# A change to a kernel

A Trainium2 kernel in raw Bass. Each change is traced through the code before it is run; then its result is given, and at the end why.

## The inputs

The reference program's inputs, by name, type and shape:

~~~text
x: float32 [32, 32, 512]
ctx_1024: float32 [32, 257, 512]
mask_1x1xSxS2_ff0: float32 [1, 1, 32, 257]
L0_xattn_Wq: float32 [512, 512]
L0_xattn_bq: float32 [512]
L0_xattn_Wk: float32 [512, 512]
L0_xattn_bk: float32 [512]
L0_xattn_Wv: float32 [512, 512]
L0_xattn_bv: float32 [512]
L0_xattn_Wo: float32 [512, 512]
L0_xattn_bo: float32 [512]
L0_attn_Wqkv: float32 [1536, 512]
L0_attn_bqkv: float32 [1536]
L0_attn_Wproj: float32 [512, 512]
L0_attn_bproj: float32 [512]
L0_attn_qn_w: float32 [32]
L0_attn_kn_w: float32 [32]
L0_ffn_mix_kernel: float32 [3, 512]
L0_ffn_W1: float32 [9, 512, 128]
L0_ffn_b1: float32 [9, 128]
L0_ffn_W2: float32 [9, 128, 512]
L0_ffn_b2: float32 [9, 512]
L0_ffn_Wo1: float32 [512, 128]
L0_ffn_bo1: float32 [128]
L0_ffn_Wo2: float32 [128, 9]
L0_ffn_bo2: float32 [9]
L0_ffn_gamma: float32 [512]
L0_ffn_beta: float32 [512]
~~~

## The kernel

This version passes the check below. Parts that the changes do not touch are left out, as marked.

~~~python
import numpy as np
import concourse.bass as bass
from concourse import mybir
from contextlib import ExitStack
F32 = mybir.dt.float32
F32R = mybir.dt.float32r
I32 = mybir.dt.int32
ALU = mybir.AluOpType
ACT = mybir.ActivationFunctionType
AX = mybir.AxisListType
P = 128
D = 512
H, HD = 16, 32
B, S = 32, 32
T = B * S
NT = T // P
# ... lines 17 to 20 left out
E = 9
# ... lines 22 to 26 left out
def need(eng, sem, value):
    if isinstance(value, (int, np.integer)) and value <= 0:
        return
    eng.wait_ge(sem, value)
class Chain:
    def __init__(self, eng, sem, start=0):
        self.eng, self.sem, self.start, self.k = eng, sem, start, 0
# ... lines 34 to 41 left out
        ch.link(eng.scalar_tensor_tensor(out=t, in0=y, scalar=-0.5, in1=y, op0=ALU.mult, op1=ALU.mult))
        ch.link(eng.tensor_tensor(t, t, v, ALU.mult))
        ch.link(eng.scalar_tensor_tensor(out=y, in0=t, scalar=1.5, in1=y, op0=ALU.add, op1=ALU.mult))
def build(nc, io, out):
    ctx = ExitStack()
    with ctx:
        def sb(name, shape, dt=F32, c=ctx):
            return c.enter_context(nc.sbuf_tensor(name, shape, dt))
        def sem(name, c=ctx):
            return c.enter_context(nc.semaphore(name))
        x_nat = sb("x_nat", [P, NT, D])
        ident = sb("ident", [P, P])
        raw = sb("raw", [P, 2, CT * D])
# ... lines 55 to 62 left out
        with ExitStack() as attention:
            W_both = sb("W_both", [P, 2, 5, CT * D], F32R, attention)
            W_hi, W_lo = W_both[:, 0], W_both[:, 1]
            cross_attention(nc, io, x_nat, ident, O_T, raw, W_hi, W_lo, bv, bo, o_b, o_first, w_in, whi, wlo, seen)
        experts = sb("experts", [P, 2, 5, CT * D])
        self_attention_and_experts(nc, io, out, x_nat, ident, O_T, raw, W_both, experts, bv, bo, o_b, first_pair, w_in, whi, wlo, seen)
def three(eng, out, a_hi, a_lo, b_hi, b_lo, first, last):
    eng.matmul(out, a_hi, b_hi, start=first, stop=False)
    eng.matmul(out, a_lo, b_hi, start=False, stop=False)
    return eng.matmul(out, a_hi, b_lo, start=False, stop=last)
def cross_attention(nc, io, x_nat, ident, O_T, raw, W_hi, W_lo, bv, bo, o_b, o_first, w_in, whi, wlo, seen):
    with ExitStack() as ctx:
# ... lines 75 to 78 left out
        def sem(name):
            return ctx.enter_context(nc.semaphore(name))
# ... lines 81 to 130 left out
        wk_raw = raw[:, 1, :].rearrange("p (c n) -> p c n", c=CT)
# ... lines 132 to 137 left out
        dt_made, pb_done, ot_made, tr_done, pt_act, pt_dve, pv_done, o_out = (
            sem(n) for n in ("dt_made", "pb_done", "ot_made", "tr_done", "pt_act", "pt_dve", "pv_done", "o_out"))
# ... lines 140 to 142 left out
        def _(eng):
            for i, half in enumerate((slice(0, CT * D // 2), slice(CT * D // 2, CT * D))):
                eng.dma_start(raw[:, 1, half], io["wk"][:, half]).then_inc(wk_in[i], 16)
                eng.dma_start(p_flat[:, half], io["ctx"][0][:, half]).then_inc(ctx_in[0] if i else ctx0_in, 16)
            eng.dma_start(x_nat[:, 0:4, :], io["x"][:, 0:4, :]).then_inc(x_in[0], 16)
            eng.dma_start(bq[:, :], io["bq"]).then_inc(bias_in, 16)
            eng.dma_start(bk[:, :], io["bk"]).then_inc(bias_in, 16)
            eng.dma_start(m_flat[:, 0:CT * D], io["wv"]).then_inc(wv_in, 16)
            eng.dma_start(raw[:, 0, :], io["wq"]).then_inc(wq_in, 16)
            eng.dma_start(x_nat[:, 4:NT, :], io["x"][:, 4:NT, :]).then_inc(x_in[1], 16)
            eng.dma_start(tail[:, :, :], io["tail"]).then_inc(small_in, 16)
            for g in range(CT):
                strip, of_strip = bv[g * HD:(g + 1) * HD, :], io["bv"].rearrange("(r d) g -> g d r", d=HD)[g]
                eng.dma_start(strip, of_strip, allow_slow_non_contiguous=True).then_inc(small_in, 16)
            eng.dma_start(bo[:, :], row_on_all(io["bo"])).then_inc(small_in, 16)
            for h in range(4):
                eng.dma_start(mask[h * S:(h + 1) * S, :], io["mask"]).then_inc(small_in, 16)
            eng.wait_ge(wk_lo_made, 2)
            eng.dma_start(raw[:, 1, :], io["ctx"][1]).then_inc(ctx_in[1], 16)
            eng.wait_ge(wq_lo_made, 1)
            with eng.Fori(1, NT) as i:
                for p in range(2):
                    n = 2 * i + p
                    eng.wait_ge(ctx_lo, n - 1)
                    eng.dma_start(raw[:, p, :], io["ctx"][n]).then_inc(ctx_in[p], 16)
            eng.wait_ge(ctx_lo, NPAIR - 1)
            for g in range(CT):
                strip = raw[g * HD:(g + 1) * HD, 0, :].rearrange("p (r n) -> p r n", r=CT)
                of_strip = io["w5"][0].rearrange("(r d) (g n) -> g d r n", d=HD, g=CT)[g]
                eng.dma_start(strip, of_strip).then_inc(wo_in, 16)
            eng.wait_ge(ctx_lo, NPAIR)
            eng.dma_start(raw[:, 1, :], io["w5"][1]).then_inc(w_in[1], 16)
            for p in range(2):
                eng.wait_ge(wlo, p + 1)
                eng.dma_start(raw[:, p, :], io["w5"][2 + p]).then_inc(w_in[p], 16)
        @block.gpsimd
        def _(eng):
# ... lines 180 to 184 left out
            def pair(n):
                if isinstance(n, int) and n == 0:
                    eng.wait_ge(tailT_out, 2)
                for j in range(2):
                    b = 2 * n + j
                    need(eng, s_done, 4 * (b - 1))
                    eng.tensor_copy(q_b[j][:, :, :], Q_T[:, :, bass.ds(b * S, S)]).then_inc(qb_made, 1)
                    eng.tensor_copy(K[:, :, j, SM:SK], kt32[:, :, bass.ds(b, 1)]).then_inc(k_tail, 1)
            def with_bv(n):
                cols = bass.ds(2 * n * S, 2 * S)
# ... lines 195 to 198 left out
            def with_bo(t):
                x_t = x_nat[:, bass.ds(t, 1), :]
# ... lines 201 to 220 left out
        def _(eng):
# ... lines 222 to 286 left out
            def scores(n, j):
# ... lines 288 to 299 left out
                for k in range(4):
                    for r in range(4):
                        g, rows = (r + k) % CT, slice(r * HD, (r + 1) * HD)
                        mm = eng.matmul(sc[r][g * S:(g + 1) * S, 0:SK], q_b[j][rows, g, :], K[rows, g, j, :], start=True, stop=True)
# ... lines 304 to 320 left out
            def weighted_sum(n, j):
# ... lines 322 to 334 left out
                mm.then_inc(pv_done, 1)
# ... lines 336 to 387 left out
        def _(eng):
# ... lines 389 to 406 left out
            def ctx_split(n, p, i):
# ... lines 408 to 411 left out
                split_hi(c_hi[p][:, :, :], raw[:, p, :].rearrange("p (c n) -> p c n", c=CT)).then_inc(ctx_hi, 1)
            def weight_split(i, used):
# ... lines 414 to 418 left out
                split_hi(W_hi[:, i, :], raw[:, i, :]).then_inc(whi, 1)
# ... lines 420 to 425 left out
            def v_evac(n, t):
                eng.wait_ge(kv_done, 8 * n + 5 + t)
                if t == 0:
                    need(eng, pv_done, 2 * n)
# ... lines 430 to 438 left out
            def pt_evac(n, j):
                b = 2 * n + j
                eng.wait_ge(tr_done, b + 1)
                need(eng, pv_done, b - 1)
                eng.activation(P_T[:, j, 0, :], tp[:, 0, :], ACT.Copy).then_inc(pt_act, 1)
            def first_pair():
# ... lines 445 to 457 left out
                split_hi(wq_hi, raw[:, 0, :].rearrange("p (c n) -> p c n", c=CT)).then_inc(wq_hi_made, 1)
# ... lines 459 to 514 left out
        def _(eng):
# ... lines 516 to 524 left out
            def layer_norm_stats(hf):
                eng.wait_ge(x_in[hf], 16)
                ts = slice(4 * hf, 4 * hf + 4)
                for t in range(4 * hf, 4 * hf + 4):
                    eng.bn_stats(stats[:, t, :], x_nat[:, t, :]).then_inc(dve_step, 1)
# ... lines 530 to 538 left out
            def z_make(t):
                need(eng, zT_done, t - 1)
                eng.tensor_scalar(z[:, t % 2, :], x_nat[:, t, :], mv[:, t, 0:1], rstd[:, t:t + 1],
# ... lines 542 to 553 left out
            def ctx_split(n, p):
                eng.wait_ge(ctx_hi, n + 1)
                split_lo(c_lo[p][:, :, :], raw[:, p, :].rearrange("p (c n) -> p c n", c=CT), c_hi[p][:, :, :]).then_inc(ctx_lo, 1)
            def weight_split(i):
                eng.wait_ge(whi, i + 1)
                split_lo(W_lo[:, i, :], raw[:, i, :], W_hi[:, i, :]).then_inc(wlo, 1)
# ... lines 560 to 579 left out
            def pt_evac(n, j):
                b = 2 * n + j
                eng.wait_ge(tr_done, b + 1)
                need(eng, pv_done, b - 1)
# ... lines 584 to 586 left out
                eng.tensor_tensor(otail[:, j, :, :], pb[:, 0:P].rearrange("p (g s) -> p g s", g=CT),
                                  vt[:, :, bass.ds(b, 1)].broadcast_to([P, CT, S]), ALU.mult).then_inc(ot_made, 1)
            def o_evac(n, j):
                b = 2 * n + j
                eng.wait_ge(pv_done, b + 1)
                eng.wait_ge(ot_made, b + 1)
                eng.tensor_tensor(O_T[:, :, bass.ds(b * S, S)], context_of[j].rearrange("p (g s) -> p g s", g=CT),
                                  otail[:, j, :, :], ALU.add).then_inc(o_out, 1)
            def first_pair():
# ... lines 596 to 619 left out
                split_lo(wq_lo, raw[:, 0, :].rearrange("p (c n) -> p c n", c=CT), wq_hi).then_inc(wq_lo_made, 1)
# ... lines 621 to 661 left out
def row_on_all(v):
    return v.unsqueeze(0).broadcast_to([P, v.shape[0]])
# ... lines 664 to 666 left out
def self_attention_and_experts(nc, io, out, x_nat, ident, O_T, raw, W_both, experts, bv, bo, o_b, first_pair, w_in, whi, wlo, seen):
    with ExitStack() as ctx:
# ... lines 669 to 672 left out
        def sem(name):
            return ctx.enter_context(nc.semaphore(name))
# ... lines 675 to 677 left out
        w1_all, w2_all = (experts[:, i].rearrange("p i n -> p (i n)") for i in range(2))
        bqkv, bproj = sb("bqkv", [P, 3, D]), sb("bproj", [P, D])
# ... lines 680 to 707 left out
        wo_done, x1_made, z2_made, x1b_made, z2T_done, z2hi_made, z2lo_made = (
            sem(n) for n in ("wo_done", "x1_made", "z2_made", "x1b_made", "z2T_done", "z2hi_made", "z2lo_made"))
        qkv_done, qk_out, v_out, sq_made, qkT_done, qT_out, kT_out = (
            sem(n) for n in ("qkv_done", "qk_out", "v_out2", "sq_made", "qkT_done", "qT_out", "kT_out"))
        s_done, shifted, e_made, eT_made, pv_done, o2hi_made, o2lo_made = (
# ... lines 713 to 715 left out
        NS = NT + E - 1
# ... lines 717 to 721 left out
        wo2, bo1, bo2 = sb("wo2", [P, E]), sb("bo1", [P, 1]), sb("bo2", [P, E])
        mixw = sb("mixw", [P, 3, CT])
        xm = sb("xm", [P, 2, NH * D])
        rank = sb("rank", [P, E])
        gs, key, top = sb("gs", [P, NH, E]), sb("key", [P, NH, E]), sb("top", [P, NH])
        choice = sb("choice", [P, NT, E])
        ones, above, iota = sb("ones", [P, P]), sb("above", [P, P]), sb("iota", [P, P])
        block_rows, first_row, token = sb("block_rows", [P, NB]), sb("first_row", [P, 1]), sb("token", [P, NT])
        weight_at, expert_of = sb("weight_at", [P, 2]), sb("expert_of", [P, KB])
        chosen, in_all = sb("chosen", [P, NT, E]), sb("in_all", [P, E, BLK])
        place, within, of_block = sb("place", [P, NT]), sb("within", [P, NT]), sb("of_block", [P, NT])
        place_i = sb("place_i", [P, NT], I32)
        whole = sb("whole", [P, P], I32)
        row_marks = sq.rearrange("p (t n) -> p t n", t=NT)
        block_marks = qk_qT[:, 0:NT * NB].rearrange("p (t n) -> p t n", t=NT)
        tokens_T, used, first_slot = sb("tokens_T", [NB, P]), sb("used", [NB, 1]), sb("first_slot", [NB, 1])
        listed = sb("listed", [NB, NS])
        to_slot, from_slot, none = sb("to_slot", [P, NS], I32), sb("from_slot", [P, NS], I32), sb("none", [P, NS])
        at = sb("at", [1, 2 * NS], I32)
        of_slot = sb("of_slot", [KB, NS], F32R)
        b1_raw, biases = sb("b1_raw", [KB, P]), sb("biases", [KB, P + D], F32R)
        total, mean, squares = sb("total", [P, NS]), sb("mean", [P, NS]), sb("squares", [P, NS])
        root_in, root, ln_eps = sb("root_in", [P, NS]), sb("root", [P, NS]), sb("ln_eps", [P, 1])
        variance_made = sem("variance_made")
        def th_of(g):
            at = (D, 0, 2 * P, 3 * P)[g]
            return bqkv[:, 0:2, :].rearrange("p a n -> p (a n)")[:, at:at + (GROUPS[g][1] - GROUPS[g][0]) * P]
        gamma, beta = bproj[:, :], bo[:, :]
        g_raw = raw[:, 0, 3 * D:].rearrange("p (c n) -> p c n", c=CT)
        b2_raw = raw[0:KB, 1, 3 * D:]
# ... lines 752 to 762 stand in the diff
            return xm[:, 1, k % NH * D:(k % NH + 1) * D]
        def x_T(k):
            return (e, e_T)[k % 2]
        def h_rows(k):
            return z3s[:, k % 2 * P:(k % 2 + 1) * P]
        def h_T(k):
            return z3s[:, (2 + k % 2) * P:(3 + k % 2) * P]
        lists = (pw[0], pt[0], pw[0], pt[0])
        places = (pw[0], pt[0], pw[0])
        found = pw[0]
        map_bank, census_bank = pa[:, 2, :], pw[1]
        def last_bank(c):
            return pw[1] if c < 2 else pt[1]
        def rows_bank(u):
            return pa[:, (0, 1, 3)[u % 3], :]
        def xT_bank(k):
            return pt[(k + 1) % 2][:, :]
        def h_bank(k):
            return (pw[0][:, 0:P], pa[:, 0, 0:P])[k % 2]
        def hT_bank(k):
            return (pw[1][:, 0:P], pa[:, 1, 0:P])[k % 2]
# ... lines 784 to 790 stand in the diff
                "mix_made g_done th_made gs_done choice_made step3 pos_done places_made placed_made map_done "
                "counted found_pe found_dve rowsT_done rows_out").split())
        (xT_done, xT_out, h_done, h_out, hT_done, hT_out, y_done, mean_made, squares_made,
         root_made, fin, last_mixed) = (
# ... lines 795 to 801 stand in the diff
        USED, LISTED, GATHER, WEIGHTS, SCATTER = 1, 2, 3, 4, 5
        def steps(eng, body):
            for it in range(3):
                body(it)
            with eng.Fori(3, NT - LEAD) as i:
                body(i)
            for it in range(NT - LEAD, NT):
                body(it)
        def wo_bank(t):
            if isinstance(t, int) and t <= LEAD + 2:
                return (pw[0][:, :], pw[1][:, :], pa[:, 0, :], pa[:, 1, :], pa[:, 2, :])[t]
            return pw[0][:, :]
        def o_halves(t):
            if isinstance(t, int) and t <= LEAD + 1:
                cols = slice(t * P, (t + 1) * P)
                return o_first if t == 0 else (w_hi[4][:, :, cols], w_lo[4][:, :, cols])
            return o_hi[:, :, :], o_lo[:, :, :]
        def k_bank(it):
            return pt[1] if isinstance(it, int) and it == 1 else pw[0]
        def has(it, lag):
            return not isinstance(it, int) or 0 <= it - lag < NT
        block = ctx.enter_context(nc.Block())
        @block.sync
        def _(eng):
            eng.dma_start(qk_w[:, :], io["qk_w"]).then_inc(small_in, 16)
            eng.dma_start(mixw[:, :, :].rearrange("p a c -> p (a c)"), io["mixw"]).then_inc(small_in, 16)
            for name, dst in (("bqkv", bqkv[:, :, :].rearrange("p a n -> p (a n)")), ("bproj", bproj[:, :]), ("beta", beta)):
                eng.dma_start(dst, row_on_all(io[name])).then_inc(small_in, 16)
            eng.wait_ge(wlo, 3)
            eng.dma_start(raw[:, 0, :], io["w5"][4]).then_inc(w_in[0], 16)
            eng.wait_ge(wlo, 4)
            eng.wait_ge(wp_lo, 1)
            eng.dma_start(g_raw, io["wo1"].rearrange("p (c n) -> p c n", c=CT)).then_inc(ex_in, 16)
            for name, dst in (("wo2", wo2[:, :]), ("bo1", bo1[:, :])):
                eng.dma_start(dst, io[name]).then_inc(ex_in, 16)
            for r in (slice(0, E), slice(32, KB)):
# ... lines 838 to 847 stand in the diff
                eng.wait_ge(z3_made, u + 2)
                eng.dma_start(at_rows(u, 1), z3s[:, :]).then_inc(z_stored, 16)
            def x_rows(u):
                eng.wait_ge(xb_made, u + 1)
                eng.dma_start(at_rows(u, 2), x_nat[:, u, :]).then_inc(rows_in, 16)
            def m_rows(u):
                eng.wait_ge(rows_out, u + 1)
                eng.dma_start(at_rows(u, 0), mixed_rows(u)).then_inc(rows_in, 16)
            eng.sem_inc(z_stored, 16)
            for u in range(5):
                z_rows(u)
                if u:
                    x_rows(u - 1)
            eng.wait_ge(wo_done, NT)
            load(0)
# ... lines 863 to 875 stand in the diff
                m_rows(u)
            x_rows(6)
# ... lines 878 to 883 stand in the diff
                o_t = O_T[:, :, bass.ds(t * P, P)]
                hi, lo = o_halves(t)
                eng.wait_ge(ohi_made, t)
                eng.sem_inc(pool_seen, 1)
                eng.tensor_tensor(lo, o_t, hi.bitcast(F32), ALU.subtract).then_inc(olo_made, 1)
            own = Chain(eng, pool_step)
            def inverse_deviation(k, shift_made):
                one = slice(k, k + 1)
                own.link(eng.tensor_scalar(var_eps[:, one], mv[:, k, 1:2], LN_EPS, 1.0, ALU.add, ALU.mult))
                own.link(eng.tensor_tensor(rstd[:, one], var_eps[:, one], power[:, one], ALU.pow))
                eng.tensor_scalar(shift[:, one], mv[:, k, 0:1], rstd[:, one], -1.0, ALU.mult, ALU.mult).then_inc(shift_made, 1)
            def norm1(t):
                eng.wait_ge(st1_made, t + 1)
                need(eng, z2_made, t)
                eng.sem_inc(pool_seen, 1)
                inverse_deviation(0, shift1_made)
            def norm3(u):
                eng.wait_ge(st3_made, u + 1)
                eng.wait_ge(z3_made, u + 1)
                eng.sem_inc(pool_seen, 1)
                inverse_deviation(1, shift3_made)
            def head_norm(i, u):
                heads = slice(i * H, (i + 1) * H)
                eng.wait_ge(ms_made[i], u + 1)
                eng.sem_inc(pool_seen, 1)
                own.link(eng.tensor_scalar(ms_eps[:, heads], ms[:, heads], 1.0 / HD, RMS_EPS, ALU.mult, ALU.add))
                need(eng, norm_made[i], u)
                eng.sem_inc(pool_seen, 1)
                eng.tensor_tensor(rms[:, heads], ms_eps[:, heads], power[:, heads], ALU.pow).then_inc(rms_made[i], 1)
            def with_bproj(t):
                x_t = x_nat[:, bass.ds(t, 1), :]
                eng.wait_ge(z2_made, t + 1)
                eng.sem_inc(pool_seen, 1)
                eng.tensor_tensor(x_t, x_t, bproj[:, :].unsqueeze(1), ALU.add).then_inc(x1b_made, 1)
            def with_beta(u):
                x_u = x_nat[:, u, :]
# ... lines 920 to 922 left out
            def make_tables():
# ... lines 924 to 940 left out
                assert ch.k == TABLES
            def mix(u):
                z = O_T[:, :, bass.ds(u * P, P)].rearrange("p c (b s) -> p c b s", s=S)
# ... lines 944 to 972 left out
                    head_norm(0, it - 1)
                if has(it, 4):
                    with_beta(it - 4)
            own.link(eng.memset(power[:, :], -0.5))
            eng.sem_inc(mix_made, 1)
            eng.sem_inc(shift3_made, 1)
            cols = slice(T - 2 * S, T)
            eng.tensor_tensor(O_T[:, :, cols], O_T[:, :, cols], bv[:, :].unsqueeze(2).broadcast_to([P, CT, 2 * S]),
                              ALU.add).then_inc(ov_last, 1)
            for t in range(2, LEAD + 2):
                o_rest(t)
            norm1(0)
            eng.wait_ge(small_in, 5 * 16)
            for it in range(1, NT):
                body(it)
                if it == 2:
                    make_tables()
            head_norm(1, NT - 2)
            norm3(NT - 3)
            mix(NT - 4)
            head_norm(0, NT - 1)
            head_norm(1, NT - 1)
            mix(NT - 3)
            norm3(NT - 2)
            with_bproj(NT - 1)
            with_beta(NT - 4)
            with_beta(NT - 3)
            mix(NT - 2)
            norm3(NT - 1)
            with_beta(NT - 2)
# ... lines 1003 to 1011 stand in the diff
                eng.tensor_tensor(root[:, one], root_in[:, one], power[:, 0:1], ALU.pow).then_inc(root_made, 1)
            def scatter(k):
                eng.wait_ge(fin, k + 1)
                if k == 0:
                    eng.wait_ge(found_dve, SCATTER)
                eng.indirect_dma_start(out_rows, bass.IndirectOffsetOnAxis(from_slot[:, k:k + 1], 0), result(k), None,
                                       bounds_check=T - 1, oob_is_err=False).then_inc(stored[k % NH], 16)
# ... lines 1019 to 1032 stand in the diff
        @block.tensor
        def _(eng):
            def project(out, hi, lo, i):
                for c in range(CT):
                    mm = three(eng, out, hi[:, c, :], lo[:, c, :], w_hi[i][:, c, :], w_lo[i][:, c, :], c == 0, c == CT - 1)
                return mm
            eng.sem_inc(z3T_done, 1)
            def z2_transposes(t):
                eng.wait_ge(z2_made, t + 1)
                need(eng, qT_out, t - 1)
                if not has(t, 2):
                    need(eng, z2lo_made, t)
                for c in range(CT):
                    mm = eng.transpose(pt[0][:, c * P:(c + 1) * P], z2[:, c * P:(c + 1) * P], ident[:, :])
                mm.then_inc(z2T_done, 1)
            def wo_proj(t):
                if isinstance(t, int) and t == 0:
                    eng.wait_ge(wlo, 1)
                elif isinstance(t, int) and t == 1:
                    eng.wait_ge(olo1_made, 1)
                else:
                    eng.wait_ge(olo_made, t - 1)
                if has(t, LEAD + 3):
                    eng.wait_ge(qk_out, 2 * (t - LEAD - 1))
                project(wo_bank(t), *o_halves(t), 0).then_inc(wo_done, 1)
            def out_proj(it):
                u = it - 3
                eng.wait_ge(o2lo_made, u + 1)
                if has(it, 2):
                    eng.wait_ge(v_out, u + 2)
                else:
                    eng.wait_ge(x2_made, u)
                project(pw[1][:, :], o2_hi, o2_lo, 4).then_inc(proj_done, 1)
            def qk_transposes(it):
                u = it - 2
                need(eng, z2lo_made, u + 2 if has(it, 1) else u + 1)
                for i in range(2):
# ... lines 1070 to 1074 left out
                    mm.then_inc(qkT_done, 1)
            def qkv(it, i):
# ... lines 1077 to 1101 left out
                project(bank[:, :], z2_hi, z2_lo, i + 1).then_inc(qkv_done, 1)
            def scores(it):
# ... lines 1104 to 1110 left out
                for g in range(CT):
                    for b in range(4):
                        for r in range(4):
                            rows, cols = slice(r * HD, (r + 1) * HD), slice(b * S, (b + 1) * S)
                            mm = eng.matmul(pa[cols, r, g * S:(g + 1) * S], q_T[rows, g, cols], k_T[rows, g, cols],
                                            start=True, stop=True)
                mm.then_inc(s_done, 1)
            def weighted_sum(it):
# ... lines 1119 to 1128 left out
                mm.then_inc(pv_done, 1)
# ... lines 1130 to 1178 left out
            def gate(g, cs=range(CT)):
                a, b = GROUPS[g]
                if g == 0 and 0 in cs:
                    eng.wait_ge(ex_in, 8 * 16)
# ... lines 1183 to 1193 left out
            def gate_scores(g):
                a, b = GROUPS[g]
                eng.wait_ge(th_made, g + 1)
                for i in range(b - a):
                    to = lists[g][:, i * E:(i + 1) * E]
                    mm = eng.matmul(to, th_of(g)[:, i * P:(i + 1) * P], wo2[:, :], start=True, stop=True)
                mm.then_inc(gs_done, 1)
            def positions(q):
# ... lines 1202 to 1204 left out
                to = places[q][:, 0:(b - a) * E]
                eng.wait_ge(choice_made, q + 1 if q < 2 else len(GROUPS))
                eng.wait_ge(counted, b - 1)
                eng.matmul(to, above[:, :], choice[:, a:b, :].rearrange("p t e -> p (t e)"), start=True, stop=False)
                eng.matmul(to, ones[:, :], chosen[:, a:b, :].rearrange("p t e -> p (t e)"), start=False,
                           stop=True).then_inc(pos_done, 1)
            def map_tiles(q):
                a, b = PLACED[q]
                eng.wait_ge(placed_made, q + 1)
                if q == 0:
                    eng.wait_ge(o2lo_made, NT)
                for t in range(a, b):
                    mm = eng.matmul(map_bank[0:NB, 0:P], block_marks[:, t, :], row_marks[:, t, :], start=t == 0, stop=t == NT - 1)
                mm.then_inc(map_done, 1)
            def rows_transposes(u):
                for c in range(CT):
                    mixed_rows_made(u, c)
                if u == 0:
                    eng.wait_ge(o2lo_made, NT)
                need(eng, rows_out, u - 2)
                for c in range(CT):
                    mm = eng.transpose(rows_bank(u)[:, c * P:(c + 1) * P], O_T[:, c, u * P:(u + 1) * P], ident[:, :])
                mm.then_inc(rowsT_done, 1)
            def census():
                eng.wait_ge(counted, NT)
                eng.matmul(census_bank[0:NB, 0:1], in_all[:, :, :].rearrange("p e k -> p (e k)"), ones[:, 0:1],
                           start=True, stop=True).then_inc(found_pe, 1)
            def ranks():
                eng.wait_ge(found_dve, USED)
                eng.matmul(census_bank[0:NB, 0:1], above[0:NB, 0:NB], used[:, :], start=True, stop=True).then_inc(found_pe, 1)
            def slot_lists():
                eng.wait_ge(places_made, len(PLACED))
                eng.wait_ge(rows_out, NT + 1)
                eng.wait_ge(found_dve, LISTED)
                eng.matmul(found[:, 0:NS], tokens_T[:, :], listed[:, :], start=True, stop=True)
                for i in range(2):
# ... lines 1241 to 1251 stand in the diff
                    mm = eng.transpose(xT_bank(k)[:, c * P:(c + 1) * P], x[:, c * P:(c + 1) * P], ident[:, :])
                mm.then_inc(xT_done, 1)
            def hidden(k):
                if k == 0:
                    eng.wait_ge(found_dve, SCATTER)
                w_at = eng.value_load(at[0:1, NS + k:NS + k + 1], min_val=0, max_val=2 * 3 * D + 2 * P)
                eng.wait_ge(xT_out, k + 1)
                need(eng, h_out, k - 1)
                eng.matmul(h_bank(k), of_slot[:, k:k + 1].broadcast_to([KB, P]), biases[:, 0:P], start=True, stop=False)
                for c in range(CT):
                    mm = eng.matmul(h_bank(k), x_T(k)[:, c * P:(c + 1) * P], w1_all[:, bass.ds(w_at + c * 3 * P, P)],
                                    start=False, stop=c == CT - 1)
                mm.then_inc(h_done, 1)
            def h_transpose(k):
                eng.wait_ge(h_out, k + 1)
                need(eng, hT_out, k - 1)
                eng.transpose(hT_bank(k), h_rows(k), ident[:, :]).then_inc(hT_done, 1)
            def outputs(k):
                w_at = eng.value_load(at[0:1, k:k + 1], min_val=0, max_val=(E - 1) * D)
                eng.wait_ge(hT_out, k + 1)
                need(eng, mean_made, k - 1)
                eng.matmul(y_bank(k), of_slot[:, k:k + 1].broadcast_to([KB, P]), biases[:, P:P + D], start=True, stop=False)
                eng.matmul(y_bank(k), h_T(k), w2_all[:, bass.ds(w_at, D)], start=False, stop=True).then_inc(y_done, 1)
            steps(eng, body)
            out_proj(NT)
            qk_transposes(NT)
            qkv(NT, 0)
            scores(NT)
            qkv(NT, 1)
            qkv(NT, 2)
            weighted_sum(NT)
# ... lines 1283 to 1319 left out
            for k in range(1, NS):
# ... lines 1321 to 1323 left out
                if k + 1 < NS and k > 1:
# ... lines 1325 to 1329 left out
            h_transpose(NS - 1)
            outputs(NS - 1)
        @block.scalar
        def _(eng):
            eng.sem_inc(parts_made, 1)
            eng.sem_inc(z3_made, 1)
            def weight_split(i):
# ... lines 1337 to 1339 left out
                eng.activation(w_hi[i][:, :, :], raw[:, i % 2, :].rearrange("p (c n) -> p c n", c=CT),
                               ACT.Copy).then_inc(whi, 1)
            def o_split(t):
                if not (isinstance(t, int) and t <= LEAD + 2):
                    eng.wait_ge(wo_done, t)
                eng.activation(o_halves(t)[0], O_T[:, :, bass.ds(t * P, P)], ACT.Copy).then_inc(ohi_made, 1)
            def z2_make(it):
                need(eng, z2T_done, it)
                eng.wait_ge(shift1_made, it + 1)
                eng.activation(z2[:, :].unsqueeze(1), x_nat[:, bass.ds(it, 1), :], ACT.Identity, bias=shift[:, 0:1],
                               scale=rstd[:, 0:1]).then_inc(z2_made, 1)
            def z3_make(it):
# ... lines 1352 to 1355 left out
                eng.activation(z3s[:, :].unsqueeze(1), x_nat[:, bass.ds(u, 1), :], ACT.Identity, bias=shift[:, 1:2],
                               scale=rstd[:, 1:2]).then_inc(z3_made, 1)
            def qk_evac(it):
                u = it - 2
                eng.wait_ge(qkT_done, 2 * u + 1)
# ... lines 1361 to 1363 left out
                eng.wait_ge(qkT_done, 2 * u + 2)
# ... lines 1365 to 1374 left out
            def o2_split(it):
                u = it - 2
                eng.wait_ge(pv_done, u + 1)
# ... lines 1378 to 1380 left out
            def mix_parts(it, some=(1, 0, 2)):
# ... lines 1382 to 1384 left out
                for a in some:
                    dst = (o_b, O_T, mixed)[a]
                    for c in range(CT):
                        to = dst[:, c, bass.ds(u * P, P)] if a == 1 else dst[:, c, :]
                        eng.activation(to, pt[1][:, c * P:(c + 1) * P], ACT.Copy,
                                       scale=mixw[:, a, c:c + 1]).then_inc(parts_made, 1)
            def body(it):
# ... lines 1392 to 1417 left out
                need(eng, qkv_done, 3 * it)
# ... lines 1419 to 1421 left out
            def mix_end():
# ... lines 1423 to 1425 left out
                for c, a, to in (*((c, 1, O_T[:, c, u * P:(u + 1) * P]) for c in range(CT)), (last, 0, o_b[:, last, :]),
                                 (last, 2, mixed[:, last, :])):
                    eng.activation(to, last_bank(c)[:, c * P:(c + 1) * P], ACT.Copy, scale=mixw[:, a, c:c + 1]).then_inc(parts_made, 1)
# ... lines 1429 to 1493 left out
            for k in range(1, NS):
                hT_evac(k - 1)
                if k + 1 < NS and k > 1:
# ... lines 1497 to 1502 left out
            hT_evac(NS - 1)
            deviations(NS - 2)
            deviations(NS - 1)
        @block.vector
        def _(eng):
            count = {"at": 0}
            def weight_split(i):
                eng.wait_ge(whi, i + 1)
                eng.tensor_tensor(w_lo[i][:, :, :], raw[:, i % 2, :].rearrange("p (c n) -> p c n", c=CT),
# ... lines 1512 to 1516 left out
            def take_x1(t):
                x_t = x_nat[:, bass.ds(t, 1), :]
# ... lines 1519 to 1521 left out
            def x1_stats(it, ch):
                eng.wait_ge(x1_made, it + 1)
                eng.sem_inc(dve_seen, 1)
                ch.link(eng.bn_stats(stats[:, 0, :], x_nat[:, bass.ds(it, 1), :]))
# ... lines 1526 to 1528 left out
            def take_x2(it):
                u = it - 3
                x_u = x_nat[:, bass.ds(u, 1), :]
                eng.wait_ge(x1b_made, u + 1)
# ... lines 1533 to 1535 left out
            def x2_stats(it, ch):
# ... lines 1537 to 1539 left out
                ch.link(eng.bn_stats(stats[:, 1, :], x_nat[:, bass.ds(u, 1), :]))
# ... lines 1541 to 1543 left out
            def q_evac(it):
                eng.wait_ge(qkv_done, 3 * (it - 1) + 1)
                need(eng, qkT_done, 2 * (it - 1))
                eng.tensor_tensor(qk[:, 0, :], pw[0][:, :], bqkv[:, 0, :], ALU.add).then_inc(qk_out, 1)
            def k_evac(it):
                eng.wait_ge(qkv_done, 3 * (it - 1) + 2)
                eng.tensor_tensor(qk[:, 1, :], k_bank(it)[:, :], bqkv[:, 1, :], ALU.add).then_inc(qk_out, 1)
            def v_evac(it):
                eng.wait_ge(qkv_done, 3 * it)
                need(eng, pv_done, it - 1)
                eng.tensor_tensor(v, pw[1][:, :], bqkv[:, 2, :], ALU.add).then_inc(v_out, 1)
# ... lines 1555 to 1574 left out
            def probabilities(it, ch):
# ... lines 1576 to 1581 left out
                need(eng, pv_done, u)
# ... lines 1583 to 1590 left out
            def body(it):
# ... lines 1592 to 1615 left out
                if isinstance(it, int) and it == 1:
                    eng.wait_ge(whi, 5)
                    eng.tensor_tensor(w_lo[4], raw[:, 0, :].rearrange("p (c n) -> p c n", c=CT), w_hi[4].bitcast(F32),
# ... lines 1619 to 1647 left out
                if whole:
                    assert ch.k == PER_STEP
# ... lines 1650 to 1653 left out
            def split_biases():
                hi, lo = slice(0, E), slice(32, KB)
                eng.wait_ge(ex_in, 8 * 16)
# ... lines 1657 to 1672 left out
            def choose(g):
# ... lines 1674 to 1693 left out
                for t in range(a, b):
                    need(eng, counted, t)
                    to, this, before = chosen[:, (t + 1) % NT, :], key[:, t - a, :], chosen[:, t, :]
                    if t == NT - 1:
                        to = in_all[:, :, :]
                        this, before = (x.unsqueeze(2).broadcast_to([P, E, BLK]) for x in (this, before))
                    eng.scalar_tensor_tensor(out=to, in0=this, scalar=top[:, t - a:t - a + 1],
# ... lines 1701 to 1715 left out
            def mark_places(q):
                a, b = PLACED[q]
                for marks, of, all_, size in ((block_marks, of_block, block_rows, NB), (row_marks, within, iota, P)):
                    eng_bc = [P, b - a, size]
                    ch3.link(eng.tensor_tensor(marks[:, a:b, :], all_[:, :].unsqueeze(1).broadcast_to(eng_bc),
                                               of[:, a:b].unsqueeze(2).broadcast_to(eng_bc), ALU.is_equal))
# ... lines 1722 to 1724 left out
                u = NT - 1
                left, right = slice(0, S - 1), slice(1, S)
                for c in range(CT - 1):
                    z3T = last_bank(c)[:, c * P:(c + 1) * P].rearrange("p (b s) -> p b s", s=S)
                    x = O_T[:, c, u * P:(u + 1) * P].rearrange("p (b s) -> p b s", s=S)
                    eng.wait_ge(parts_made, 3 * CT * u + 1 + (CT + 2 if c >= 2 else 2))
                    ch3.link(eng.scalar_tensor_tensor(out=x[:, :, right], in0=z3T[:, :, left], scalar=mixw[:, 0, c:c + 1],
                                                      in1=x[:, :, right], op0=ALU.mult, op1=ALU.add))
                    eng.scalar_tensor_tensor(out=x[:, :, left], in0=z3T[:, :, right], scalar=mixw[:, 2, c:c + 1],
                                             in1=x[:, :, left], op0=ALU.mult, op1=ALU.add).then_inc(last_mixed, 1)
            def find_blocks():
                eng.wait_ge(found_pe, CENSUS)
                eng.tensor_tensor(used[:, :], census_bank[0:NB, 0:1], first_row[0:NB, :], ALU.is_gt).then_inc(found_dve, 1)
            def list_blocks():
                eng.wait_ge(found_pe, RANKS)
                ch3.link(eng.tensor_copy(first_slot[:, :], census_bank[0:NB, 0:1]))
                eng.tensor_scalar(listed[:, :], iota[0:NB, 0:NS], first_slot[:, :], used[:, :], ALU.is_equal,
                                  ALU.mult).then_inc(found_dve, 1)
            def list_tokens():
                tokens = found[:, 0:NS]
                eng.wait_ge(found_pe, SLOTS)
                eng.tensor_scalar(to_slot[:, :], tokens, 1.0, 0.0, ALU.subtract, ALU.max).then_inc(found_dve, 1)
                ch3.link(eng.tensor_copy(at[:, :], found[0:1, NS:3 * NS]))
                eng.tensor_copy(of_slot[:, :], found[0:KB, 3 * NS:4 * NS]).then_inc(found_dve, 1)
                ch3.link(eng.tensor_scalar(none[:, :], tokens, 0.0, float(T + 1), ALU.is_equal, ALU.mult))
                eng.scalar_tensor_tensor(out=from_slot[:, :], in0=tokens, scalar=-1.0, in1=none[:, :], op0=ALU.add,
                                         op1=ALU.add).then_inc(found_dve, 1)
            def residual(k):
                one = slice(k, k + 1)
                eng.wait_ge(y_done, k + 1)
                ch3.link(eng.tensor_tensor_reduce(slot(k, 1), y_bank(k), slot(k, 1), 1.0, 0.0, ALU.add, ALU.add, total[:, one]))
# ... lines 1756 to 1762 stand in the diff
                                                  op0=ALU.add, op1=ALU.mult))
            def finish(k):
                eng.wait_ge(root_made, k + 1)
                eng.scalar_tensor_tensor(out=result(k), in0=result(k), scalar=root[:, k:k + 1], in1=slot(k, 2),
                                         op0=ALU.mult, op1=ALU.add).then_inc(fin, 1)
            for it in range(NT):
                body(it)
                if it == 4:
                    split_biases()
                if it == 5:
                    weight_offsets()
            ch = Chain(eng, step, count["at"])
            head_norm(NT - 2, 1)
            take_x2(NT)
            x2_stats(NT, ch)
            q_evac(NT)
            shift_scores(NT, ch)
            mean_squares(NT, 0)
            probabilities(NT, ch)
            k_evac(NT)
            head_norm(NT - 1, 0)
            mean_squares(NT, 1)
            v_evac(NT)
            o2_split(NT)
            head_norm(NT - 1, 1)
            take_x2(NT + 1)
            x2_stats(NT + 1, ch)
            shift_scores(NT + 1, ch)
            probabilities(NT + 1, ch)
            choose(0)
            o2_split(NT + 1)
# ... lines 1794 to 1808 left out
            for k in range(NS - 1):
# ... lines 1810 to 1813 left out
            residual(NS - 1)
            finish(NS - 2)
            centre(NS - 1)
            finish(NS - 1)
def kernel(**inputs):
# ... lines 1819 to 1822 left out
    def rows(w):
# ... lines 1824 to 1827 left out
    laid = {
# ... lines 1829 to 1832 left out
        "wq": rows(a["L0_xattn_Wq"].T), "wk": rows(a["L0_xattn_Wk"].T), "wv": rows(a["L0_xattn_Wv"].T),
        "w5": np.stack([rows(w) for w in [a["L0_xattn_Wo"].T, *np.split(a["L0_attn_Wqkv"].T, 3, axis=1), a["L0_attn_Wproj"].T]]),
        "bo": a["L0_xattn_bo"], "bqkv": a["L0_attn_bqkv"], "bproj": a["L0_attn_bproj"],
        "qk_w": np.stack([np.tile(a["L0_attn_qn_w"], P // HD), np.tile(a["L0_attn_kn_w"], P // HD)], axis=1),
        "w1": np.stack([rows(w.transpose(1, 0, 2).reshape(D, -1)) for w in np.split(a["L0_ffn_W1"], 3)]),
        "w2": np.stack([w.transpose(1, 0, 2).reshape(DM, -1) for w in np.split(a["L0_ffn_W2"], 3)]),
        "wo1": rows(a["L0_ffn_Wo1"]), "wo2": a["L0_ffn_Wo2"],
        "b1": a["L0_ffn_b1"].T, "bo1": a["L0_ffn_bo1"].reshape(DM, 1), "b2": a["L0_ffn_b2"], "bo2": a["L0_ffn_bo2"],
        "mixw": a["L0_ffn_mix_kernel"].reshape(3, CT, P).transpose(2, 0, 1).reshape(P, 3 * CT),
        "gamma": a["L0_ffn_gamma"], "beta": a["L0_ffn_beta"],
# ... lines 1843 to 1845 left out
    io = {k: nc.dram_tensor(k + "_dram", v.shape, mybir.dt.from_np(v.dtype), kind="ExternalInput").ap() for k, v in laid.items()}
    out = nc.dram_tensor("out_dram", (NT, P, D), F32, kind="ExternalOutput").ap()
    build(nc, io, out)
    r = run_bass_kernel_spmd(nc, [{k + "_dram": v for k, v in laid.items()}], core_ids=[0])
    return r.results[0]["out_dram"].reshape(B, S, D)
~~~

## The check

Each version is built for the chip and then run in the instruction-level simulator with its race detector on. The run must end, and the outputs must be finite and agree with the reference within bounds. A version can fail by a data race, a semaphore race, a deadlock, NaN or inf, wrong values, a read of memory that it has not written, or a refusal by the build. The simulator fills memory that was never written with NaN and refuses most reads of bytes that still belong to an earlier tile. The race detector takes semaphore waits and drains, with what follows from them, as order. Queue order serves between TensorE's matmuls and transposes, except in the row-tile case below; on another engine it does not order a compute instruction's write after an earlier compute instruction's read, whatever the distance. It also counts as data races, when nothing orders them, two engines on one PSUM bank and 32-partition quadrant, reads included; two matmuls from different row tiles of one tiling mode into one bank and quadrant; and two Pool instructions in which different Q7 cores both read or both write the same 16 partitions, the cores being counted from each operand's start partition. A wait on an engine's compute instruction covers its earlier compute instructions. Most reads of SBUF or PSUM bytes last written under another tensor's name are refused, padding included.

## Change 1, to the kernel above

~~~diff
--- before.py
+++ after.py
@@ -752,11 +752,15 @@
         rows = nc.dram_tensor("rows", (T, 3 * D), F32).ap()
         out_rows = out.rearrange("t p d -> (t p) d")
         O_flat = O_T[:, :, :].rearrange("p c t -> p (c t)")
+        x_flat = x_nat[:, :, :].rearrange("p t d -> p (t d)")
         slots = [sq_v[:, :], qk_qT[:, :], xm[:, 0, 0:3 * D], O_flat[:, 0:3 * D], O_flat[:, 3 * D:6 * D],
-                 raw[:, 0, 0:3 * D], raw[:, 1, 0:3 * D]]
-        RING = len(slots)
+                 raw[:, 0, 0:3 * D], raw[:, 1, 0:3 * D], x_flat[:, 0:3 * D], x_flat[:, 3 * D:6 * D],
+                 bqkv[:, :, :].rearrange("p a n -> p (a n)"),
+                 *(w[:, (3 + i) * 3 * D:(4 + i) * 3 * D] for w in (w1_all, w2_all) for i in range(3))]
+        AHEAD = 10
+        assert len(slots) == NS
         def slot(k, part):
-            return slots[k % RING][:, part * D:(part + 1) * D]
+            return slots[k][:, part * D:(part + 1) * D]
         def mixed_rows(u):
             return xm[:, u // NH, u % NH * D:(u % NH + 1) * D]
         def result(k):
@@ -784,7 +788,7 @@
         def y_bank(k):
             return pa[:, 2 + k % 2, :]
         tables, z_stored, xb_made, rows_in = sem("tables"), sem("z_stored"), sem("xb_made"), sem("rows_in")
-        ex_in, exw_in = sem("ex_in"), sem("exw_in")
+        ex_in, exw_in, gamma_in = sem("ex_in"), sem("exw_in"), sem("gamma_in")
         (mix_made, g_done, th_made, gs_done, choice_made, step3, pos_done, places_made, placed_made, map_done,
          counted, found_pe, found_dve, rowsT_done, rows_out) = (
             sem("x_" + n) for n in (
@@ -795,7 +799,7 @@
             sem("s_" + n) for n in (
                 "xT_done xT_out h_done h_out hT_done hT_out y_done mean_made squares_made "
                 "root_made fin last_mixed").split())
-        slot_in = [sem(f"slot_in{i}") for i in range(RING)]
+        slot_in = [sem(f"slot_in{i}") for i in range(8)]
         stored = [sem(f"stored{i}") for i in range(NH)]
         TABLES = 18
         CENSUS, RANKS, SLOTS = 1, 2, 3
@@ -838,10 +842,11 @@
                 eng.dma_start(b2_raw[r, :], io["b2"]).then_inc(ex_in, 16)
                 eng.dma_start(b1_raw[r, :], io["b1"].rearrange("m e -> e m"), allow_slow_non_contiguous=True).then_inc(ex_in, 16)
             eng.dma_start(bo2[:, :], row_on_all(io["bo2"])).then_inc(ex_in, 16)
-            def load(i):
+            def load(i, layers=(0, 1)):
                 n = 3 * D
-                eng.dma_start(w1_all[:, i * n:(i + 1) * n], io["w1"][i]).then_inc(exw_in, 16)
-                eng.dma_start(w2_all[:, i * n:(i + 1) * n], io["w2"][i]).then_inc(exw_in, 16)
+                for layer in layers:
+                    to, of = (w1_all, w2_all)[layer], io[("w1", "w2")[layer]]
+                    eng.dma_start(to[:, i * n:(i + 1) * n], of[i]).then_inc(exw_in, 16)
             def at_rows(u, part):
                 return rows[u * P:(u + 1) * P, part * D:(part + 1) * D]
             def z_rows(u):
@@ -863,13 +868,13 @@
             z_rows(5)
             eng.wait_ge(qkv_done, 3 * NT - 2)
             load(1)
-            eng.wait_ge(qkv_done, 3 * NT - 1)
-            load(2)
             x_rows(4)
+            eng.wait_ge(qkT_done, 2 * NT)
+            load(2, (0,))
             x_rows(5)
-            eng.wait_ge(x1b_made, NT)
-            eng.dma_start(gamma, row_on_all(io["gamma"])).then_inc(exw_in, 16)
             z_rows(6)
+            eng.wait_ge(pv_done, NT)
+            load(2, (1,))
             m_rows(0)
             z_rows(7)
             for u in range(1, 5):
@@ -878,6 +883,8 @@
             x_rows(7)
             for u in range(5, NT):
                 m_rows(u)
+            eng.wait_ge(x1b_made, NT)
+            eng.dma_start(gamma, row_on_all(io["gamma"])).then_inc(gamma_in, 16)
         @block.gpsimd
         def _(eng):
             def o_rest(t):
@@ -1003,9 +1010,8 @@
             mix_end()
             with_beta(NT - 1)
             def gather(k):
-                need(eng, fin, k - RING + 1)
-                eng.indirect_dma_start(slots[k % RING], None, rows,
-                                       bass.IndirectOffsetOnAxis(to_slot[:, k:k + 1], 0)).then_inc(slot_in[k % RING], 16)
+                eng.indirect_dma_start(slots[k], None, rows,
+                                       bass.IndirectOffsetOnAxis(to_slot[:, k:k + 1], 0)).then_inc(slot_in[k % len(slot_in)], 16)
             def make_root(k):
                 one = slice(k, k + 1)
                 eng.wait_ge(variance_made, k + 1)
@@ -1019,14 +1025,14 @@
             eng.wait_ge(rows_in, 2 * NT * 16)
             eng.wait_ge(z_stored, (NT + 1) * 16)
             eng.wait_ge(found_dve, GATHER)
-            for k in range(RING):
+            for k in range(AHEAD):
                 gather(k)
             for k in range(NS):
                 make_root(k)
                 if k:
                     scatter(k - 1)
-                    if k + RING - 1 < NS:
-                        gather(k + RING - 1)
+                if k + AHEAD < NS:
+                    gather(k + AHEAD)
             scatter(NS - 1)
             for i in range(NH):
                 eng.wait_ge(stored[i], len(range(i, NS, NH)) * 16)
@@ -1241,11 +1247,11 @@
                     eng.matmul(found[0:1, (1 + i) * NS:(2 + i) * NS], weight_at[0:NB, i:i + 1], listed[:, :], start=True, stop=True)
                 eng.matmul(found[0:KB, 3 * NS:4 * NS], expert_of[0:NB, :], listed[:, :], start=True, stop=True).then_inc(found_pe, 1)
             def idle(n):
-                eng.wait_ge(exw_in, 7 * 16)
+                eng.wait_ge(exw_in, 6 * 16)
                 for _ in range(n):
                     eng.matmul(pa[:, 2, :], ident[:, :], w1_all[:, 0:D], start=True, stop=True)
             def x_transposes(k):
-                eng.wait_ge(slot_in[k % RING], 16 * (k // RING + 1))
+                eng.wait_ge(slot_in[k % len(slot_in)], 16 * (k // len(slot_in) + 1))
                 need(eng, xT_out, k - 1)
                 x = slot(k, 0)
                 for c in range(CT):
@@ -1756,7 +1762,7 @@
                 eng.tensor_scalar(mean[:, one], total[:, one], -1.0 / D, None, ALU.mult).then_inc(mean_made, 1)
             def centre(k):
                 if k == 0:
-                    eng.wait_ge(exw_in, 7 * 16)
+                    eng.wait_ge(gamma_in, 16)
                 eng.wait_ge(mean_made, k + 1)
                 need(eng, stored[k % NH], k // NH * 16)
                 ch3.link(eng.scalar_tensor_tensor(out=result(k), in0=slot(k, 1), scalar=mean[:, k:k + 1], in1=gamma,
~~~

### Trace

1. The hunks, in order.
- Slots: `x_flat` is added. `slots` grows from 7 to 16 entries: two in `x_nat`, one over `bqkv`, and three each in `w1_all` and `w2_all`. `RING` goes, `AHEAD = 10` comes, and `slot(k, part)` indexes by k.
- A semaphore `gamma_in` is added.
- `slot_in` becomes 8 semaphores (it was 7, equal to RING).
- `load` takes `layers`.
- Sync queue: load 2 is split behind `qkT_done` 2*NT and `pv_done` NT, and the gamma load moves to the end on `gamma_in`.
- `gather`: the wait on `fin` goes, and the increment goes to `slot_in[k % 8]`.
- Pool's main loop: 10 gathers up front, then gather k+10 in trip k.
- PE: `idle` waits for 6*16, and `x_transposes` waits on `slot_in[k % 8]`.
- DVE: `centre(0)` waits on `gamma_in`.

2. Slot count and bounds. NT = 1024/128 = 8 and NS = 8+9-1 = 16. The list has 7+2+1+6 = 16 entries, so the assert holds. `w1_all` has 5*2048 = 10240 columns, and the new slots cover (3+i)*1536 up to 9216. `x_flat` has 4096 columns and 3072 are used. `bqkv` has exactly 1536. All are in bounds.

3. Do weight reads meet the new slots in the same tensors? `hidden` reads at most 3328 + 3*384 + 128 = 4608 columns, and `outputs` at most 4096+512 = 4608. The first slot starts at 3*1536 = 4608. They are disjoint even when the registers are taken at their maxima.

4. `experts` lies where `W_both` was. Columns 4608 to 9216 cover parts of w_hi/w_lo[2], [3] and [4], last read by `project`. The last `out_proj` must precede the gating of the last tile, and `gather(0)` follows `eng.wait_ge(found_dve, GATHER)`. That value needs `found_pe` SLOTS from `slot_lists`, which follows the projections on PE. A later PE instruction's completion covers the earlier ones, so these reads are over. The gather writes under the name `experts` and `slot(k, ...)` reads under that name.

5. x_nat slots 7 and 8 cover tiles 0 to 5. Their late readers are the `x_rows` DMAs, and Pool waits `rows_in` 2*NT*16 = 256, the full total of 8 `x_rows` and 8 `m_rows`. `x_rows(u)` itself waits `xb_made`, after beta was added to the tile. The `z_stored` wait of 9*16 is also the full total. Closed.

6. bqkv slot 9: the biases are read by DVE's q, k and v evacuations, before `list_tokens` on that engine. `th_of` data is read by `gate_scores` on PE, whose results feed `choose` and then the lists. Both precede `found_dve` GATHER. Closed.

7. Load 2. Layer 0 writes w1 columns 3072 to 4608, over w_hi[1] and w_hi[2]. The old wait was `qkv_done` 3*NT-1 = 23. `qk_transposes(it)` handles tile it-2 and adds 2 to `qkT_done`, so 16 comes only at it = 9. In PE's tail `qkv(NT, 1)` stands in the it = 8 group, before it. Layer 1 waits `pv_done` 8, from it = 9 as well. Both waits are at least as late as the old one.

8. Can the delayed sync queue deadlock? `z_rows(6)` now waits behind `qkT_done` 16. The consumer of its completion is the z3 of tile 7 (z3s is a single buffer), which needs the attention output of tile 7 and so already lies after `qkT_done` 16 in dataflow. `m_rows(0)` needs `rows_out`, and `rows_transposes(0)` already waits `o2lo_made` NT, after `pv_done` 8. `rows_in` is awaited, as printed, only before the gathers. No cycle appears. The place where `idle` is called is left out, so its position against `pv_done` 8 cannot be checked.

9. Weights and gamma. `exw_in` gets 2+2+1+1 = 6 increments of 16, and `idle` waits for all 96. Gamma is written to bproj after `x1b_made` NT, when `with_bproj` is finished, and alone raises `gamma_in`. `centre(0)` waits for 16 before its first read. Nothing ahead of gamma on the sync queue waits for `centre`. Closed.

10. `slot_in` before the change. Gather k+7 shared a semaphore with gather k, and `need(eng, fin, k - RING + 1)` held gather 7 until `fin` >= 1. `fin` 1 follows `y_done` 1, which follows PE's wait `slot_in[0]` >= 16. At most one DMA per semaphore was in flight, and the earlier wait was already over.

11. `slot_in` after the change, by hand:
- Gathers 0 to 9 issue back to back, with no wait in `for k in range(AHEAD): gather(k)`.
- Gather 0 increments `slot_in[0]` by 16, and so does gather 8. Gathers 1 and 9 share `slot_in[1]`.
- Gather 10 (`slot_in[2]`) follows `make_root(0)`, which waits `variance_made` 1. That is only block 0's variance.
- PE's `x_transposes(0)` waits `slot_in[0]` >= 16*(0//8+1) = 16. `x_transposes(8)` waits for 32.

12. Can the wait for 16 be met by something other than gather 0? The Trainium skill's DMA page says a DMA's 16 comes from engines that finish independently, and that when two DMAs in flight share one semaphore, a wait for the first's count can pass on early completions of the second. Here 15 increments of gather 0 plus 1 of gather 8 would give 16 while part of slot 0 has not landed. Pool's queue order does not close this, since the same page says two DMAs through one engine are not ordered in their writes.

13. Does any other edge order gather 8 after PE's wait? Gather 8 has its own destination, `x_flat[:, 3 * D:6 * D]`, and the only waits ahead of it on Pool are `rows_in`, `z_stored` and `found_dve` GATHER, all before gather 0. None comes from `x_transposes(0)`. The pair on `slot_in[1]` is open in the same way.

14. The middle and the end. Gather 10 waits for block 0 only, while its partner is waited for in `x_transposes(2)`. Whether PE has reached that wait by `variance_made` 1 depends on left-out lines. For gather 15 (trip 5, `slot_in[7]`), the same loop gives `variance_made` 6 while the partner's wait is at block 7. The first two pairs need no such argument: they are unordered for certain.

15. The other shared semaphores. `stored[k % NH]`: scatter k+NH needs `fin` k+NH+1, which follows `centre(k+NH)` and its wait for scatter k. `small_in`, `ex_in` and `rows_in` are waited for at their totals where printed. The chip can read slot 0 early, so a data race on it is a consequence of the same fault, but the ambiguous wait comes first.

16. Weighing. Buffers, bounds, weight loads and gamma hold up. The fault is `AHEAD = 10` over 8 semaphores: the waits for 16 on `slot_in[0]` and `slot_in[1]` can be met by increments of gathers 8 and 9, on every schedule in which the gathers issue as written. A secondary effect is an unordered read of the slot. The forecast is a semaphore race at the first gathers. The remaining chance of a pass lies in the detector taking gathers of one queue as completing in order.

Verdict before the run: it fails with a semaphore race (chance of passing: 15 in 100).

### Result

The version failed with a semaphore race.

~~~text
SemaphoreRace: PE (I-4823) waits for semaphore $244 slot_in0 >= 16, which can be met by Pool (I-3136) (incremented it to 16) and also by Pool (I-3160) (incremented it to 32): on hardware the wait may pass after either.
~~~

## Trying a fix

Steps 11 to 13 found this: PE's wait in `x_transposes(0)` is I-4823, Pool's I-3136 is gather 0 and I-3160 gather 8. `AHEAD = 10` exceeds the 8 semaphores; the lookahead must equal that count, since further semaphores would likely pass number 255 from `$244`.

~~~diff
--- before.py
+++ after.py
@@ -758,5 +758,5 @@
                  bqkv[:, :, :].rearrange("p a n -> p (a n)"),
                  *(w[:, (3 + i) * 3 * D:(4 + i) * 3 * D] for w in (w1_all, w2_all) for i in range(3))]
-        AHEAD = 10
+        AHEAD = 8
         assert len(slots) == NS
         def slot(k, part):
~~~

Gather k+8 now follows `make_root(k)`. Its wait for `variance_made` k+1 lies after `y_done` k+1 and so after PE's wait for gather k, which orders all eight pairs. Every slot keeps its own buffer and no `fin` wait returns to `gather`. The semaphore count is unchanged. The remaining risks are `variance_made` being raised in left-out lines, and a fault around the delayed loads or `idle` that the first message hid. Chance of passing: 86 in 100.

The patched version passed the check.

The run confirms that `AHEAD = 8` removes the race with all 16 slots kept; it was not run on a chip. The patch cures the fault and gives up part of the lookahead: gathers 8 and 9 move from the opening burst into trips 0 and 1, and gathers 10 to 15 each issue two trips later. "must equal that count" is false: a smaller lookahead would do. That more semaphores would "likely pass number 255" guesses at left-out lines, as does the forecast's link through `variance_made`. Ten semaphores, if available, are another place to mend.

## Why change 1 failed

The deciding rule is that, between DMAs on one semaphore, an increment which a wait did not count is safe only when it is ordered after that wait, or after the increments that the wait counted. The Trainium skill's DMA page gives the ground: one semaphore per in-flight slot. Before the change, the `fin` wait in `gather` put each later increment behind PE's wait.

A chip could be harmed too: 15 increments of gather 0 and one of gather 8 would pass the wait with part of slot 0 stale. That page reports such stale reads on trn2. This kernel on a chip: not run.

The trace in hindsight. Steps 11 and 12 decided it, and their finding holds.

Step 13 is false where it says "the only waits ahead of it on Pool are `rows_in`, `z_stored` and `found_dve` GATHER". Pool waits earlier too, as in `eng.wait_ge(st1_made, t + 1)`. No printed one of those depends on `x_transposes(0)`, so the step's finding stands.

The result settles step 16's doubt: for the wait on `slot_in[0]`, the checker does not take the increments of gathers 0 and 8, both on Pool's queue, as landing in order. Step 8 left the place of `idle` open. The patched version keeps the delayed sync queue and passed, so no deadlock arises there. Step 14 leaves the pair of gathers 2 and 10 to left-out lines, and neither run settles it for `AHEAD = 10`. The early read of slot 0 in step 15 goes away in the patched version with the shared flight.

To carry over. When a change deepens a DMA prefetch and drops the wait that held it back, compare the number of transfers started without a consumer's wait with the number of semaphores they rotate over. Distinct destination buffers do not make a shared completion count safe.
